# A change to a kernel

A Trainium2 kernel in raw Bass. Each change is traced through the code before it is run; then its result is given, and at the end why.

## The inputs

From the reference program:

~~~python
kernel_name = 'mk_hybrid_d1_jaxref_r8_b0eea7'
~~~

The reference program's inputs, by name, type and shape:

~~~text
L0_attn_a_x: float32 [4, 1024, 128]
L0_attn_a_Wv: float32 [128, 256]
L0_attn_a_bv: float32 [256]
L0_attn_a_Wg: float32 [128, 256]
L0_attn_a_bg: float32 [256]
L0_attn_a_Win: float32 [128, 128]
L0_attn_a_bin_: float32 [128]
L0_attn_a_Wout: float32 [256, 128]
L0_attn_a_bout: float32 [128]
L0_attn_a_g_qq: float32 [128]
L0_attn_a_b_qq: float32 [128]
L0_attn_a_g_qk: float32 [128]
L0_attn_a_b_qk: float32 [128]
L0_attn_a_g_lq: float32 [128]
L0_attn_a_b_lq: float32 [128]
L0_attn_a_g_lk: float32 [128]
L0_attn_a_b_lk: float32 [128]
L0_attn_b_q_w: float32 [16, 64, 128]
L0_attn_b_q_b: float32 [16, 1, 64]
L0_attn_b_k_w: float32 [16, 64, 128]
L0_attn_b_k_b: float32 [16, 1, 64]
L0_attn_b_v_w: float32 [16, 64, 128]
L0_attn_b_v_b: float32 [16, 1, 64]
L0_attn_b_l_w: float32 [128, 1024]
L0_attn_b_l_b: float32 [1, 128]
L0_ffn_Wr: float32 [128, 8]
L0_ffn_W1: float32 [8, 128, 512]
L0_ffn_b1: float32 [8, 512]
L0_ffn_W2: float32 [8, 512, 128]
L0_ffn_b2: float32 [8, 128]
~~~

## The kernel

This version passes the check below. Parts that the changes do not touch are left out, as marked.

~~~python
from contextlib import ExitStack
import concourse.bass as bass
from concourse import mybir
F32 = mybir.dt.float32
F32R = mybir.dt.float32r
BF16 = mybir.dt.bfloat16
U32 = mybir.dt.uint32
I32 = mybir.dt.int32
ALU = mybir.AluOpType
ACT = mybir.ActivationFunctionType
X_AXIS = mybir.AxisListType.X
P = 128
B = 4
S = 1024
T = S // P
HALF = 512
GROUP = 32
INNER = 256
EH = INNER // P
E = 8
CAP = int(S / E * 1.25)
HID = 512
HC = HID // P
SLOTS = E * CAP
ST = SLOTS // P
HEADS = 16
HD = 64
PAIRS = HEADS // 2
EPS = 1e-5
NEWTON = 3
SKIPPED = float(4 * B * SLOTS)
WQ, WQ2, WK, WV = 0, P, 2 * P, 3 * P
def bass_hybrid(nc, x, wv, bv, wg, win, wout, bout, cols_a, wr, w1, b1, w2, b2, wqkv, bqk, bvv, wl, bl, out):
    with ExitStack() as keep:
        def sb(name, shape, dt=F32, stack=keep):
            return stack.enter_context(nc.sbuf_tensor(name, shape, dt))
        def sem(name):
            return keep.enter_context(nc.semaphore(name))
        bank = keep.enter_context(nc.psum_tensor("bank", [P, 8, HALF], F32))
        xres = sb("xres", [P, B * T, P])
        xhat = sb("xhat", [P, T, P])
        xhat_r = sb("xhat_r", [P, T, P])
        xT = sb("xT", [P, S])
        xT_r = sb("xT_r", [P, S])
        ident = sb("ident", [P, P])
        stats = sb("stats", [P, B * T, 6])
        meanvar = sb("meanvar", [P, B * T, 2])
        rstd = sb("rstd", [P, B * T])
        half_var = sb("half_var", [P, B * T])
        varp = sb("varp", [P, B * T])
# ... lines 51 to 56 stand in the diff
        b2_sb = sb("b2_sb", [P, E])
        wr_sb = sb("wr_sb", [P, E])
        before = sb("before", [P, P], BF16)
        ones = sb("ones", [P, P], BF16)
        rev = sb("rev", [P, E])
        rowbase = sb("rowbase", [P, B, E])
        slot_no = sb("slot_no", [P, CAP])
        bl_sb = sb("bl_sb", [P, P])
        bout_sb = sb("bout_sb", [P, P])
        wl_sb = sb("wl_sb", [P, PAIRS, P])
        bqk_sb = sb("bqk_sb", [P, PAIRS, 3])
        bvv_sb = sb("bvv_sb", [P, PAIRS, P])
        wqkv_sb = sb("wqkv_sb", [P, PAIRS, 4 * P])
# ... lines 70 to 78 stand in the diff
        a_split = sem("a_split")
        c_bias = sem("c_bias")
        consts = sem("consts")
        magic_set = sem("magic_set")
        pool_step = sem("pool_step")
        dve_step = sem("dve_step")
        zeroed = sem("zeroed")
        la_xhat, la_tr, la_xT, la_hi, la_lo = (sem(n) for n in ("la_xhat", "la_tr", "la_xT", "la_hi", "la_lo"))
        lf_xhat, lf_tr, lf_xT = (sem(n) for n in ("lf_xhat", "lf_tr", "lf_xT"))
        la_rstd, lf_rstd = sem("la_rstd"), sem("lf_rstd")
        a_bias, a_lq = sem("a_bias"), sem("a_lq")
        a_xproj, a_gproj, a_vproj, a_lktr = sem("a_xproj"), sem("a_gproj"), sem("a_vproj"), sem("a_lktr")
        a_sq, a_sl, a_kv, a_o, a_out = sem("a_sq"), sem("a_sl"), sem("a_kv"), sem("a_o"), sem("a_out")
        a_xs, a_gs, a_v, a_lkt, a_usq = sem("a_xs"), sem("a_gs"), sem("a_v"), sem("a_lkt"), sem("a_usq")
        a_feat, a_vbias, a_u, a_at = sem("a_feat"), sem("a_vbias"), sem("a_u"), sem("a_at")
        a_state, a_gated, a_res = sem("a_state"), sem("a_gated"), sem("a_res")
        f_lg, f_pos, f_str, f_h, f_y, f_ytr = (sem(n) for n in ("f_lg", "f_pos", "f_str", "f_h", "f_y", "f_ytr"))
        f_sub, f_exp, f_m, f_idx = sem("f_sub"), sem("f_exp"), sem("f_m"), sem("f_idx")
        f_kept = sem("f_kept")
        f_xs, f_ha, f_ya, f_ys = (sem(n) for n in ("f_xs", "f_ha", "f_ya", "f_ys"))
        f_sc, f_ld, f_st, f_comb = (sem(n) for n in ("f_sc", "f_ld", "f_st", "f_comb"))
        f_ga = [sem("f_ga0"), sem("f_ga1")]
        f_gb = [sem("f_gb0"), sem("f_gb1")]
        c_dup = [sem("c_dup0"), sem("c_dup1")]
        c_proj, c_hi, c_pev = (sem(n) for n in ("c_proj", "c_hi", "c_pev"))
        c_low, c_high, c_phalf, g_half = sem("c_low"), sem("c_high"), sem("c_phalf"), sem("g_half")
        c_qk, c_max, c_exp, c_vs, c_av = (sem(n) for n in ("c_qk", "c_max", "c_exp", "c_vs", "c_av"))
        c_ctx = [sem("c_ctx0"), sem("c_ctx1")]
        c_out, c_res = sem("c_out"), sem("c_res")
        m_xhat, m_tr, m_xT = (sem(n) for n in ("m_xhat", "m_tr", "m_xT"))
        g_full, g_free, g_xhat, g_exp, g_chosen, g_idx = (sem(n) for n in ("g_full", "g_free", "g_xhat", "g_exp", "g_chosen", "g_idx"))
        g_sc, g_ld, g_st, g_comb = (sem(n) for n in ("g_sc", "g_ld", "g_st", "g_comb"))
        g_ga = [sem("g_ga0"), sem("g_ga1")]
        t_hi, t_lo, t_oh = sem("t_hi"), sem("t_lo"), sem("t_oh")
        t_own, t_ld, t_w, t_sum, t_res = (sem(n) for n in ("t_own", "t_ld", "t_w", "t_sum", "t_res"))
        stored = sem("stored")
        waits = sem("waits")
        def hold(engine, s, value):
            engine.wait_ge(s, value)
            engine.sem_inc(waits, 1)
        class Steps:
            def __init__(self, engine, s):
                self.engine, self.sem, self.n = engine, s, 0
            def wait(self):
                self.engine.wait_ge(self.sem, self.n)
            def done(self, ins):
                self.n = self.n + 1
                ins.then_inc(self.sem, 1)
            def then(self, ins):
                self.done(ins)
                self.wait()
        per_row = {
            a_xproj: 2, a_gproj: 4, a_vproj: 4, a_lktr: 2, a_sq: 2, a_sl: 2, a_kv: 4, a_o: 4, a_out: 2,
            a_xs: 2, a_gs: 4, a_v: 4, a_lkt: 2, a_usq: 2, a_feat: 3, a_lq: 1, a_vbias: 4, a_u: 2, a_at: 2, a_state: T - 1,
            a_gated: 4, a_res: 2,
            f_lg: 1, f_pos: 1, f_str: 3, f_h: E, f_y: E, f_ytr: 3, f_sub: 1, f_exp: 1, f_m: 1, f_idx: 1,
            f_xs: 3, f_ha: E, f_ya: E, f_ys: 3, f_ld: 16, f_st: 16, f_comb: 2 * T,
        }
        LN_ROUTE, LN_MAIN, LN_NEXT, LN_BESIDE = 0, 5, 2, 4
        N_ROUTE, N_MAIN = T, [3 * T, 3 * T, 0, 2 * T]
        def shift_vector(v, step, c0, done, n=T):
            c = slice(c0, c0 + n)
            step.wait()
            nc.vector.scalar_tensor_tensor(out=shift[:, c], in0=meanvar[:, c, 0], scalar=-1.0, in1=rstd[:, c],
                                           op0=ALU.mult, op1=ALU.mult).then_inc(done, 1)
        def a_stats_vector(v, step, row):
            stats_vector(v, step, N_MAIN[row], row, range(T))
            aggr_vector(v, step, N_MAIN[row])
        def second_rstd_vector(v, step):
            newton_vector(v, step, N_MAIN[1], NEWTON, True)
            shift_vector(v, step, N_MAIN[1], la_rstd)
        def route_rstd_vector(v, step, k):
            c0, n = (min(N_ROUTE, N_MAIN[k + 2]), 2 * T) if k + 2 < B else (N_ROUTE, T)
            if k > 0:
                v.wait_ge(lf_xhat, 2 * k)
                v.wait_ge(la_xhat, 2 * (k + 2))
            newton_vector(v, step, c0, NEWTON, True, n)
            shift_vector(v, step, c0, lf_rstd, n)
        def xhat_scalar(c0, b, xh, half, done):
            for t in range(4 * half, 4 * half + 4):
# ... lines 159 to 161 left out
        def a_rows_scalar(a, row):
# ... lines 163 to 167 left out
            for half in range(2):
                xhat_scalar(N_MAIN[row], row, xhat, half, la_xhat)
# ... lines 170 to 177 left out
        def last_norm_vector(v, step):
            k = B - 1
            stats_vector(v, step, 0, k, range(T))
# ... lines 181 to 187 left out
        def bias_gpsimd(p, row):
            xb = xres[:, row * T:(row + 1) * T, :]
            p.wait_ge(la_xhat, 2 * (row + 1))
            nc.gpsimd.tensor_tensor(xb, xb, bout_sb[:].unsqueeze(1).to_broadcast([P, T, P]), ALU.add).then_inc(a_bias, 1)
        def xT_scalar(a, row, bk):
            for h in range(2):
                c = slice(h * HALF, (h + 1) * HALF)
                a.wait_ge(la_tr, 2 * row + h + 1)
                nc.scalar.activation(xT[:, c], bank[:, bk + h, :], ACT.Copy).then_inc(la_xT, 1)
                a.wait_ge(la_xT, 2 * row + h + 1)
                nc.scalar.activation(xT_hi[:, c], xT[:, c], ACT.Copy).then_inc(la_hi, 1)
        def xT_lo_vector(v, row):
            for h in range(2):
                c = slice(h * HALF, (h + 1) * HALF)
                v.wait_ge(la_hi, 2 * row + h + 1)
                nc.vector.tensor_tensor(xT_lo[:, c], xT[:, c], xT_hi[:, c].bitcast(F32), ALU.subtract).then_inc(la_lo, 1)
# ... lines 204 to 215 left out
        def route_turn_scalar(a, k, bk):
            for h in range(2):
                a.wait_ge(lf_tr, 2 * k + h + 1)
                nc.scalar.activation(xT_r[:, h * HALF:(h + 1) * HALF], bank[:, bk + h, :], ACT.Copy).then_inc(lf_xT, 1)
# ... lines 220 to 263 left out
        def slots_tensor(pe, m, src, places):
            pe.wait_ge(f_ld, 16 * (m + 1))
            for bk, lo, hi in places:
                for i in range(lo, hi):
                    ins = nc.tensor.transpose(bank[:, bk, cols(i - lo)], src[:, i, :], ident[:])
# ... lines 269 to 317 left out
        def first_norm_scalar(a):
            def beside(e):
                if e == E:
                    for h in range(2):
                        c = slice(h * HALF, (h + 1) * HALF)
                        a.wait_ge(m_tr, h + 1)
                        nc.scalar.activation(xT[:, c], bank[:, LN_MAIN + h, :], ACT.Copy).then_inc(m_xT, 1)
# ... lines 325 to 328 left out
        def slots_scalar(a, m, places):
            for i, (bk, lo, hi) in enumerate(places):
                a.wait_ge(f_str, 3 * m + i + 1)
                nc.scalar.activation(xsT[:, lo * P:hi * P], bank[:, bk, 0:(hi - lo) * P], ACT.Copy).then_inc(f_xs, 1)
        def experts_scalar(a, m, beside, kept_st=None):
# ... lines 334 to 354 left out
            for i, (bk, lo, hi) in enumerate(TR):
                a.wait_ge(f_ytr, 3 * m + i + 1)
                nc.scalar.activation(slots_sb[:, lo:hi, :], bank[:, bk, 0:(hi - lo) * P].rearrange("p (t c) -> p t c", c=P),
                                     ACT.Copy).then_inc(f_ys, 1)
        def logits_vector(v, step, m, bk):
# ... lines 360 to 362 left out
            nc.vector.tensor_tensor(lg[:], logits, over_e(nmax[:]), ALU.subtract).then_inc(f_sub, 1)
# ... lines 364 to 382 left out
        def over_experts_gpsimd(step, dst, src, n, op):
            a, b = halves_4[:, 0:n, :], halves_2[:, 0:n, :]
            step.then(nc.gpsimd.tensor_tensor(a, src[:, :, 0:4], src[:, :, 4:8], op))
            step.then(nc.gpsimd.tensor_tensor(b, a[:, :, 0:2], a[:, :, 2:4], op))
            step.then(nc.gpsimd.tensor_tensor(dst.unsqueeze(2), b[:, :, 0:1], b[:, :, 1:2], op))
# ... lines 388 to 414 left out
        def combine_tiles(v, step, m, b, k, tiles):
# ... lines 416 to 422 left out
            for t in tiles:
                xr = xres[:, bass.ds(b * T + t, 1), :].rearrange("p a c -> p (a c)")
# ... lines 425 to 490 left out
        wa_sb = sb("wa_sb", [P, P + 2 * INNER], stack=stage_a)
        wa_hi, wa_lo = (sb(n, [P, P + 2 * INNER], F32R, stack=stage_a) for n in ("wa_hi", "wa_lo"))
        WG, WVA = P, P + INNER
        wout_sb = sb("wout_sb", [P, EH, P], stack=stage_a)
        bv_sb = sb("bv_sb", [P, INNER], stack=stage_a)
        ca = sb("ca", [P, 11], stack=stage_a)
# ... lines 497 to 509 left out
        def a_tensor(pe, row, route=None, places=None, turn=False, slots=None):
            r = row + 1
            for h in range(2):
                pe.wait_ge(la_hi, 2 * row + h + 1)
                x_hi, x_lo, o = xT_hi[:, cols(h, HALF)], xT_lo[:, cols(h, HALF)], bank[:, 1 - h, :]
                nc.tensor.matmul(o, wa_hi[:, 0:P], x_hi, start=True, stop=False)
                nc.tensor.matmul(o, wa_lo[:, 0:P], x_hi, start=False, stop=False)
                pe.wait_ge(la_lo, 2 * row + h + 1)
                nc.tensor.matmul(o, wa_hi[:, 0:P], x_lo, start=False, stop=True).then_inc(a_xproj, 1)
# ... lines 519 to 521 left out
            for e in range(EH):
                c = slice(WG + e * P, WG + (e + 1) * P)
                for h in range(2):
                    x_hi, x_lo, o = xT_hi[:, cols(h, HALF)], xT_lo[:, cols(h, HALF)], bank[:, 4 - 2 * e + h, :]
                    nc.tensor.matmul(o, wa_hi[:, c], x_hi, start=True, stop=False)
                    nc.tensor.matmul(o, wa_lo[:, c], x_hi, start=False, stop=False)
                    nc.tensor.matmul(o, wa_hi[:, c], x_lo, start=False, stop=True).then_inc(a_gproj, 1)
            pe.wait_ge(a_res, 2 * r)
            for t in range(T):
# ... lines 531 to 533 left out
                nc.tensor.matmul(o, x_hi, wa_hi[:, WVA:], start=True, stop=False)
                nc.tensor.matmul(o, x_hi, wa_lo[:, WVA:], start=False, stop=False)
                ins = nc.tensor.matmul(o, x_lo, wa_hi[:, WVA:], start=False, stop=True)
# ... lines 537 to 595 left out
        def a_scalar(a, row, route=None, turn=False):
            r = row + 1
            for h in range(2):
                a.wait_ge(a_xproj, 2 * r + h + 1)
                nc.scalar.activation(base[:, cols(h, HALF)], bank[:, 1 - h, :], ACT.Silu, bias=ca[:, 2:3]).then_inc(a_xs, 1)
            for e in range(EH):
                for h in range(2):
                    a.wait_ge(a_gproj, 4 * r + 2 * e + h + 1)
                    nc.scalar.activation(gateT[:, e, cols(h, HALF)], bank[:, 4 - 2 * e + h, :], ACT.Silu,
                                         bias=ca[:, e:e + 1]).then_inc(a_gs, 1)
            a.wait_ge(a_xs, 2 * r + 2)
            nc.scalar.activation(lqT[:], base[:], ACT.Identity, bias=ca[:, 8:9], scale=ca[:, 7:8]).then_inc(a_lq, 1)
            for k in range(4):
                a.wait_ge(a_vbias, 4 * r + k + 1)
                nc.scalar.activation(vact[:, 2 * k:2 * k + 2, :], vact[:, 2 * k:2 * k + 2, :], ACT.Silu).then_inc(a_v, 1)
            for h in range(2):
                a.wait_ge(a_lktr, 2 * r + h + 1)
                nc.scalar.activation(lk[:, 4 * h:4 * h + 4, :], bank[:, 4 + h, :].rearrange("p (t c) -> p t c", c=P),
                                     ACT.Copy).then_inc(a_lkt, 1)
# ... lines 615 to 627 left out
        def a_residual_vector(v, row):
            r = row + 1
            v.wait_ge(a_bias, row + 1)
            for h in range(2):
                v.wait_ge(a_out, 2 * r + h + 1)
                xr = xres[:, row * T + 4 * h:row * T + 4 * h + 4, :]
                nc.vector.tensor_tensor(xr, bank[:, 6 + h, :].rearrange("p (t c) -> p t c", c=P), xr, ALU.add).then_inc(a_res, 1)
            hold(v, a_res, 2 * r + 2)
        def a_vector(v, step, row, route=None, places=None):
# ... lines 637 to 643 left out
            if route is not None:
                stats_vector(v, step, N_ROUTE, route, range(T))
                aggr_vector(v, step, N_ROUTE)
            v.wait_ge(a_xs, 2 * r + 2)
            for dst, c in ((lkT, 9), (qkT, 5), (qqT, 3)):
                nc.vector.tensor_scalar(dst[:], base[:], ca[:, c:c + 1], ca[:, c + 1:c + 2], ALU.mult, ALU.add).then_inc(a_feat, 1)
# ... lines 650 to 718 left out
        PJ = (6, 7)
# ... lines 720 to 806 left out
        def out_vector(v, pi, n, src):
# ... lines 808 to 811 left out
            xr = xres[:, b * T + 4 * n:b * T + 4 * n + 4, :]
            xr = xr.rearrange("p (b t) c -> p b t c", b=2)
            nc.vector.tensor_tensor(xr, src.rearrange("p b (t c) -> p b t c", c=P), xr, ALU.add).then_inc(c_res, 1)
        def qk_evac(a, pi, k, src):
# ... lines 816 to 819 left out
            dst = (kst if k < 2 else qst)[par][:, cols(k % 2, HALF)].rearrange("p (b c) -> p b c", c=HALF // 2)
            c, scale = ((2, 1.0), (2, 1.0), (0, HD ** -0.5), (1, HD ** -0.5))[k]
            nc.scalar.activation(dst, src, ACT.Identity, bias=bqk_sb[:, row, c:c + 1], scale=scale).then_inc(c_hi, 1)
        def v_evac(v, pi, k, src):
            v.wait_ge(c_proj, 6 * pi + k + 1)
            nc.vector.tensor_tensor(vst[pi % 2][:, 4 * (k - 4):4 * (k - 3), :].rearrange("p (b t) c -> p b t c", b=2),
                                    src.rearrange("p b (t c) -> p b t c", c=P),
# ... lines 827 to 892 left out
        def ctx_high_scalar(a, pi):
# ... lines 894 to 896 left out
            nc.scalar.activation(ctxT[pi % 2][:, cols(1, HALF)], bank[:, CX[1], :], ACT.Copy).then_inc(c_ctx[1], 1)
# ... lines 898 to 932 left out
        def turned(bk, lo, hi, src, r):
            for t in range(lo, hi):
                for c in range(2):
                    ins = nc.tensor.matmul(bank[rows(c), bk, cols(2 * t + r, HD)], src(t)[rows(r), rows(c)], ident[rows(r), rows(r)],
# ... lines 937 to 980 left out
        def chunk_scalar(a, g):
            b = g // STEPS
            n, kind, i = CHUNK[g]
            src = bank[:, PJ[1], :]
# ... lines 985 to 991 left out
            if kind == "xr":
                nc.scalar.activation(xT_r[:, cols(i, HALF)], src, ACT.Copy).then_inc(g_free, 1)
            elif kind == "ln":
                nc.scalar.activation(xTs[(b + 1) % 2][:, cols(i, HALF)], src, ACT.Copy).then_inc(g_free, 1)
            elif kind == "slots":
                lo, hi = TR[i][1:]
                nc.scalar.activation(xsT[:, lo * P:hi * P], src[:, 0:(hi - lo) * P], ACT.Copy).then_inc(g_free, 1)
            elif kind == "answers":
                lo, hi = TR[i][1:]
                nc.scalar.activation(slots_sb[:, lo:hi, :], src[:, 0:(hi - lo) * P].rearrange("p (t c) -> p t c", c=P),
                                     ACT.Copy).then_inc(g_free, 1)
            elif kind == "up":
                e = i // 2
                for c in range(2):
                    col = e * HC + 2 * (i % 2) + c
                    ins = nc.scalar.activation(hT[:, e % 2, 2 * (i % 2) + c, :], src[:, cols(c, CAP)], ACT.Relu, bias=b1_sb[:, col:col + 1])
                ins.then_inc(g_free, 1)
            else:
                nc.scalar.activation(yT[:, cols(i, CAP)], src[:, 0:CAP], ACT.Identity, bias=b2_sb[:, i:i + 1]).then_inc(g_free, 1)
        def row_of(b, t):
            return xres[:, b * T + t, :]
        def stats_vector(v, step, c0, b, tiles):
            for t in tiles:
                step.done(nc.vector.bn_stats(stats[:, c0 + t, :], row_of(b, t)))
# ... lines 1016 to 1020 left out
        def newton_vector(v, step, c0, rounds, first, n=T):
# ... lines 1022 to 1024 left out
            if first:
# ... lines 1026 to 1028 left out
                step.then(nc.vector.tensor_tensor(y.bitcast(I32), magic[:, c], z.bitcast(I32), ALU.subtract))
# ... lines 1030 to 1033 left out
        def xhat_vector(v, c0, b, xh, half, done):
            for t in range(4 * half, 4 * half + 4):
                c = c0 + t
                ins = nc.vector.tensor_scalar(xh[:, t, :], row_of(b, t), meanvar[:, c, 0:1], rstd[:, c:c + 1], ALU.subtract, ALU.mult)
            ins.then_inc(done, 1)
        def c_norm_vector(v, step, b, piece):
            c0 = T
            if piece < 2:
                stats_vector(v, step, c0, b, range(4 * piece, 4 * piece + 4))
# ... lines 1043 to 1054 left out
            else:
                xb = xres[:, b * T:(b + 1) * T, :]
                v.wait_ge(m_xhat, 2 * (b + 1))
                step.done(nc.vector.tensor_tensor(xb, xb, bl_sb[:].unsqueeze(1).to_broadcast([P, T, P]), ALU.add))
        def f_norm_vector(v, step, b, piece):
            fb, c0 = (b - 1) % B, 0
            if piece < 2:
                if b > 0:
                    v.wait_ge(c_res, 2 * (PAIRS * b - 1) + 1 + piece)
                stats_vector(v, step, c0, fb, range(4 * piece, 4 * piece + 4))
# ... lines 1065 to 1076 left out
        def f_route_vector(v, step, b, piece):
# ... lines 1078 to 1086 left out
            if piece == 0:
                v.wait_ge(g_full, n_lg + 1)
                step.then(nc.vector.tensor_reduce(nmax[:], logits, X_AXIS, ALU.max))
                nc.vector.tensor_tensor(lg[:], logits, over_e(nmax[:]), ALU.subtract).then_inc(g_free, 1)
# ... lines 1091 to 1128 left out
        def first_combine_vector(v, step, fb, k, tiles):
# ... lines 1130 to 1134 left out
            src = yg if fb == 1 else yg2
            for t in tiles:
                c = k * T + t
                nc.vector.scalar_tensor_tensor(out=row_of(fb, t), in0=src[:, k, t, :], scalar=wtok_ring[:, fb, c:c + 1], in1=row_of(fb, t),
# ... lines 1139 to 1313 left out
        def store_out(sp, b):
            sp.dma_start(out[b * S:(b + 1) * S, :].rearrange("(t p) c -> p t c", p=P),
                         xres[:, b * T:(b + 1) * T, :]).then_inc(stored, 16)
# ... lines 1317 to 1339 left out
        def first_gathers(p):
            for fb, dst, done, g0 in ((1, yg, f_ga, 1), (2, yg2, f_gb, 9)):
                hold(p, f_comb, 2 * T * 2)
                hold(p, f_st, 16 * (fb + 2))
                for k in range(2):
                    for t in range(T):
# ... lines 1346 to 1348 left out
                        nc.gpsimd.indirect_dma_start(out=dst[:, k, t, :], out_offset=None, in_=yslots[:, :],
# ... lines 1350 to 1395 left out
        def split_last(p, step):
            hold(p, lf_xhat, 2 * B)
            for h in range(2):
# ... lines 1399 to 1401 left out
                nc.gpsimd.tensor_tensor(xh_lo[:, t, :], xhat_r[:, t, :], xh_hi[:, t, :].bitcast(F32), ALU.subtract).then_inc(t_lo, 1)
# ... lines 1403 to 1415 left out
            step.done(nc.gpsimd.tensor_scalar(skip[:], kept[:], -SKIPPED, SKIPPED, ALU.mult, ALU.add))
            step.then(nc.gpsimd.tensor_tensor(owner[:, :, :, 1], ptop[:], kept[:], ALU.mult))
            step.then(nc.gpsimd.tensor_tensor(skip[:], rowf[:], skip[:], ALU.add))
            p.wait_ge(g_sc, 256 * B)
            nc.gpsimd.tensor_copy(row_s[:], skip[:]).then_inc(f_idx, 1)
            hold(p, f_idx, B + 1)
            for k in range(2):
                for t in range(T):
                    nc.gpsimd.indirect_dma_start(out=owners[:, :], out_offset=bass.IndirectOffsetOnAxis(ap=row_s[:, k, t:t + 1], axis=0),
                                                 in_=owner[:, k, t, :], in_offset=None,
                                                 bounds_check=B * SLOTS - 1, oob_is_err=False).then_inc(t_own, 16)
        def spread_vector(v, step, m, b):
            v.wait_ge(f_pos, m + 1)
            pos = bank[:, 1, 0:T * E].rearrange("p (t e) -> p t e", e=E)
            step.done(nc.vector.tensor_scalar(keepmat[:], pos, float(CAP), None, ALU.is_lt))
            nc.vector.tensor_scalar(tmp[:], pos, float(CAP - 1), None, ALU.min).then_inc(f_kept, 1)
            step.then(nc.vector.tensor_tensor(key[:], oh[:, 0], oh[:, 1], ALU.add))
            step.then(nc.vector.tensor_tensor(kept_e[:], keepmat[:], key[:], ALU.mult))
            v.wait_ge(f_kept, B)
            step.then(nc.vector.scalar_tensor_tensor(out=place[:], in0=tmp[:], scalar=1.0, in1=kept_e[:], op0=ALU.add, op1=ALU.mult))
            for t in range(T):
                nc.vector.tensor_tensor(oh_t[t].rearrange("p (e c) -> p e c", c=CAP), slot_no[:].unsqueeze(1).to_broadcast([P, E, CAP]),
                                        place[:, t, :].unsqueeze(2).to_broadcast([P, E, CAP]), ALU.is_equal).then_inc(t_oh, 1)
        def weights_vector(v, m):
            v.wait_ge(f_str, 3 * (m + 1))
            v.wait_ge(t_hi, 3)
            v.wait_ge(t_ld, 16)
            for i in range(ST):
                nc.vector.tensor_scalar(answer_w[:, i, :], token_no[:], slot_owner[:, i, 0:1], slot_owner[:, i, 1:2],
                                        ALU.is_equal, ALU.mult).then_inc(t_w, 1)
        def answers_tensor(pe, m):
            def product(i, t):
                return nc.tensor.matmul(bank[:, t // 4, cols(t % 4)], answer_w[:, i, cols(t)], slots_sb[:, i, :],
                                        start=(i == 0 and t % 4 == 0), stop=(i == ST - 1 and t % 4 == 3))
            for n, (bk, lo, hi) in enumerate(TR[:2]):
                pe.wait_ge(f_ys, 3 * m + n + 1)
                for i in range(lo, hi):
                    pe.wait_ge(t_w, i + 1)
                    for t in range(T):
                        product(i, t)
            pe.wait_ge(f_ys, 3 * (m + 1))
            pe.wait_ge(t_w, ST)
            for t in range(T):
                for i in range(TR[2][1], ST):
                    ins = product(i, t)
                if t % 4 == 3:
                    ins.then_inc(t_sum, 1)
        def answers_vector(v):
            for h in range(2):
                v.wait_ge(t_sum, h + 1)
                xr = xres[:, (B - 1) * T + 4 * h:(B - 1) * T + 4 * h + 4, :]
                nc.vector.tensor_tensor(xr, bank[:, h, :].rearrange("p (t c) -> p t c", c=P), xr, ALU.add).then_inc(t_res, 1)
        def spread_tensor(pe, m):
            pe.wait_ge(t_lo, 2)
            for t in range(T):
                pe.wait_ge(t_oh, t + 1)
                for bk, lo, hi in SPREAD:
                    for part in (xh_hi, xh_lo):
                        ins = nc.tensor.matmul(bank[:, bk, 0:(hi - lo) * P], part[:, t, :],
                                               oh_t[t][:, lo * P:hi * P],
                                               start=(t == 0 and part is xh_hi), stop=(t == T - 1 and part is xh_lo))
                    if t == T - 1:
                        ins.then_inc(f_str, 1)
        def last_norm_tensor(pe):
            def beside(e):
                if e == 2:
                    route_turn_tensor(pe, B - 1, LN_ROUTE)
                    logits_tensor(pe, B - 1, LN_ROUTE)
                if e == 5:
                    positions(pe, B, POS_F)
            return beside
        def last_norm_scalar(a):
            def beside(e):
                if e == 2:
                    route_turn_scalar(a, B - 1, LN_ROUTE)
                if e == 3:
                    probs_scalar(a, B)
            return beside
        stage_t.close()
        block = keep.enter_context(nc.Block())
# ... lines 1496 to 1504 stand in the diff
            sp.dma_start(xres[:, T:, :], xv[:, T:, :]).then_inc(load_x, 16)
            sp.dma_start(wr_sb[:], wr).then_inc(load_r, 16)
            sp.dma_start(bl_sb[:], bl.partition_broadcast(P)).then_inc(load_f, 16)
            sp.dma_start(b1_sb[:], b1).then_inc(load_f, 16)
            sp.dma_start(b2_sb[:], b2).then_inc(load_f, 16)
            sp.dma_start(wl_sb[:], wl).then_inc(load_f, 16)
            sp.wait_ge(zeroed, ZEROED)
            sp.dma_start(w1_sb[:], w1.rearrange("e p h -> p e h")).then_inc(load_f, 16)
            sp.dma_start(w2_sb[:], w2.rearrange("e (c p) n -> p e c n", p=P)).then_inc(load_f, 16)
            sp.dma_start(wqkv_sb[:], wqkv).then_inc(load_c, 16)
            sp.dma_start(bqk_sb[:], bqk).then_inc(load_c, 16)
            sp.dma_start(bvv_sb[:], bvv.partition_broadcast(P)).then_inc(load_c, 16)
            load_slots(sp, 1, 0)
            hold(sp, a_res, 2 * (B + 1))
            for m, dst in ((2, slots2), (3, slots3)):
                if m == 3:
                    store_slots(sp, 1, 0)
                hold(sp, f_sc, 256 * m)
                hold(sp, f_ld, 16 * m)
                sp.dma_start(dst, xslots[(m - 1) * SLOTS:m * SLOTS, :].rearrange("(i p) c -> p i c", p=P)).then_inc(f_ld, 16)
            store_slots(sp, 2, 1)
            store_slots(sp, 3, 2)
            c_sync(sp)
            store_slots(sp, B, B - 2)
            hold(sp, t_own, 256)
            sp.dma_start(slot_owner[:], owners[(B - 1) * SLOTS:B * SLOTS, :].rearrange("(i p) c -> p i c", p=P)).then_inc(t_ld, 16)
            for h in range(2):
                hold(sp, t_res, h + 1)
                r = slice((B - 1) * S + h * HALF, (B - 1) * S + (h + 1) * HALF)
                sp.dma_start(out[r, :].rearrange("(t p) c -> p t c", p=P),
                             xres[:, (B - 1) * T + 4 * h:(B - 1) * T + 4 * h + 4, :]).then_inc(stored, 16)
            hold(sp, g_comb, 2 * T * B)
            store_out(sp, B - 2)
            sp.wait_ge(stored, 16 * (B + 1))
        @block.gpsimd
# ... lines 1540 to 1545 stand in the diff
            step.done(nc.gpsimd.memset(ones[:], 1.0))
            step.done(nc.gpsimd.memset(m_quad[:], 0.0))
            step.done(nc.gpsimd.memset(m_lin[:], 0.0))
            step.done(nc.gpsimd.iota(rev[:], [[-1, E]], base=E, channel_multiplier=0, allow_small_or_imprecise_dtypes=True))
            step.done(nc.gpsimd.iota(slot_no[:], [[1, CAP]], base=1, channel_multiplier=0, allow_small_or_imprecise_dtypes=True))
            step.done(nc.gpsimd.iota(rowbase[:], [[SLOTS, B], [CAP, E]], base=0, channel_multiplier=0,
                                     allow_small_or_imprecise_dtypes=True))
            step.wait()
            step.then(nc.gpsimd.affine_select(out=ident[:], in_=ident[:], compare_op=ALU.is_equal, fill=0.0, base=0,
                                              pattern=[[-1, P]], channel_multiplier=1))
            step.then(nc.gpsimd.affine_select(out=before[:], in_=before[:], compare_op=ALU.is_gt, fill=0.0, base=0,
                                              pattern=[[1, P]], channel_multiplier=-1))
            for g in range(P // GROUP):
                r = slice(g * GROUP, (g + 1) * GROUP)
                step.then(nc.gpsimd.memset(m_quad[r, r], float(INNER) ** -0.5))
                if g < P // GROUP - 1:
                    step.then(nc.gpsimd.memset(m_lin[r, (g + 1) * GROUP:P], 1.0))
                step.then(nc.gpsimd.affine_select(out=m_quad[r, r], in_=m_quad[r, r], compare_op=ALU.is_ge, fill=0.0, base=0,
                                                  pattern=[[1, GROUP]], channel_multiplier=-1))
# ... lines 1565 to 1571 stand in the diff
            nc.gpsimd.dma_start(owners.rearrange("(p i) c -> p (i c)", p=P), xhat_r[:, 0, 0:B * SLOTS * 2 // P]).then_inc(zeroed, 16)
            p.wait_ge(zeroed, ZEROED)
            for row in range(1, 3):
                bias_gpsimd(p, row)
            place_gpsimd(p, step, 1)
            scatter_in_attention(p, 1, 3)
            scatter_in_next(p, 1)
            place_gpsimd(p, step, 2)
            scatter_in_attention(p, 2)
            for i in range(3):
                beside_expert(p, i)
                scatter(p, 2, [13 + i])
            place_gpsimd(p, step, 3)
            hold(p, f_idx, 4)
            for i in range(8):
                beside_expert(p, 3 + i)
                scatter(p, 3, [2 * i, 2 * i + 1])
            gather(p, step, 1, 0)
            c_gpsimd(p)
            split_last(p, step)
            owners_gpsimd(p, step)
# ... lines 1593 to 1601 stand in the diff
            a_scalar(a, 3, 2)
            a.wait_ge(load_f, 96)
            slots_scalar(a, 1, TR)
            experts_scalar(a, 1, lambda e: None)
            slots_scalar(a, 2, SPREAD)
            experts_scalar(a, 2, lambda e: None, 16 * 2)
            slots_scalar(a, 3, SPREAD)
            experts_scalar(a, 3, first_norm_scalar(a), 16 * 3)
            c_scalar(a)
            slots_scalar(a, B, TR[:2] + [(0, *TR[2][1:])])
            experts_scalar(a, B, last_norm_scalar(a))
            slots_scalar(a, B + 1, SPREAD)
            experts_scalar(a, B + 1, lambda e: None, 16 * (B + 1))
# ... lines 1615 to 1631 stand in the diff
            a_vector(v, step, 3, 2, 1)
            kept_vector(v, step, 3, POS_F)
            combine_vector(v, step, 1, 0)
            v.wait_ge(la_tr, 2 * B)
            for piece in range(7):
                c_norm_vector(v, step, 0, piece)
            c_vector(v, step)
            last_norm_vector(v, step)
            logits_vector(v, step, B, LN_ROUTE)
            choose_vector(v, step, B)
            spread_vector(v, step, B, B - 1)
            weights_vector(v, B + 1)
            f_combine_vector(v, step, B, 0, range(T))
            answers_vector(v)
            f_combine_vector(v, step, B, 1, range(T))
        @block.tensor
# ... lines 1648 to 1654 stand in the diff
            a_tensor(pe, 3, 2, 1, slots=1)
            pe.wait_ge(load_f, 96)
            pe.wait_ge(f_sub, 4)
            experts_tensor(pe, 1, third_places_tensor(pe), (a_res, 10))
            pe.wait_ge(f_kept, 3)
            slots_tensor(pe, 2, slots2, SPREAD)
            experts_tensor(pe, 2, lambda e: None)
            slots_tensor(pe, 3, slots3, SPREAD)
            experts_tensor(pe, 3, first_norm_tensor(pe))
            c_tensor(pe)
            experts_tensor(pe, B, last_norm_tensor(pe), (c_res, 2 * NPAIRS))
            spread_tensor(pe, B)
            experts_tensor(pe, B + 1, lambda e: None)
            answers_tensor(pe, B + 1)
ZEROED = 16 * (2 * (B * ST // T) + 1)
def kernel(**inputs):
    import numpy as np
    import concourse.bacc as bacc
    from concourse.bass_utils import run_bass_kernel_spmd
    def get(name):
        return np.asarray(inputs["L0_" + name])
    def attn(name):
        return get("attn_a_" + name)
    cols_a = np.stack([*attn("bg").reshape(EH, P), attn("bin_")] +
                      [attn(n) for n in ("g_qq", "b_qq", "g_qk", "b_qk", "g_lq", "b_lq", "g_lk", "b_lk")], axis=1)
    def pairs(c, swap):
        w, b = get(f"attn_b_{c}_w").reshape(PAIRS, 2, HD, P), get(f"attn_b_{c}_b").reshape(PAIRS, 2, HD)
        w, b = (w[:, ::-1], b[:, ::-1]) if swap else (w, b)
        return w.reshape(PAIRS, P, P).transpose(2, 0, 1), b.reshape(PAIRS, P).T
    parts = [pairs(c, swap) for c, swap in (("q", False), ("q", True), ("k", False), ("v", False))]
    wqkv = np.stack([w for w, b in parts], axis=2).reshape(P, PAIRS, 4 * P)
    bqk = np.stack([b for w, b in parts[:3]], axis=2)
    arrays = {
        "x": attn("x").reshape(B * S, P), "wv": attn("Wv"), "bv": attn("bv"), "wg": attn("Wg"), "win": attn("Win"),
        "wout": attn("Wout"), "bout": attn("bout"), "cols_a": cols_a, "wr": get("ffn_Wr"), "w1": get("ffn_W1"),
        "b1": get("ffn_b1").reshape(E * HC, P).T, "w2": get("ffn_W2"), "b2": get("ffn_b2").T,
        "wqkv": wqkv, "bqk": bqk, "bvv": get("attn_b_v_b").reshape(PAIRS, P),
        "wl": get("attn_b_l_w").T.reshape(PAIRS, P, P).transpose(1, 0, 2), "bl": get("attn_b_l_b").reshape(P),
    }
    arrays = {n: np.ascontiguousarray(a) for n, a in arrays.items()}
    nc = bacc.Bacc("TRN2", target_bir_lowering=False, num_devices=1)
    args = {n: nc.dram_tensor("in_" + n, a.shape, mybir.dt.from_np(a.dtype), kind="ExternalInput").ap() for n, a in arrays.items()}
    result = nc.dram_tensor("out_x", (B * S, P), F32, kind="ExternalOutput").ap()
    bass_hybrid(nc, **args, out=result)
    r = run_bass_kernel_spmd(nc, [{"in_" + n: a for n, a in arrays.items()}], core_ids=[0])
    return r.results[0]["out_x"].reshape(B, S, P)
~~~

## The check

Each version is built for the chip and then run in the instruction-level simulator with its race detector on. The run must end, and the outputs must be finite and agree with the reference within bounds. A version can fail by a data race, a semaphore race, a deadlock, NaN or inf, wrong values, a read of memory that it has not written, or a refusal by the build. The simulator fills memory that was never written with NaN and refuses most reads of bytes that still belong to an earlier tile.

## Change 1, to the kernel above

~~~diff
--- before.py
+++ after.py
@@ -51,6 +51,8 @@
         newton = sb("newton", [P, B * T])
         shift = sb("shift", [P, B * T])
         magic = sb("magic", [P, B * T], I32)
+        warm = sb("warm", [P, 1])
+        warmed = sem("warmed")
         w1_sb = sb("w1_sb", [P, E, HID])
         w2_sb = sb("w2_sb", [P, E, HC, P])
         b1_sb = sb("b1_sb", [P, E * HC])
@@ -70,9 +72,10 @@
         xslots = nc.dram_tensor("xslots", [B * SLOTS, P], F32, kind="Internal").ap()
         owners = nc.dram_tensor("owners", [B * SLOTS, 2], F32, kind="Internal").ap()
         yslots = nc.dram_tensor("yslots", [B * SLOTS, P], F32, kind="Internal").ap()
-        load_x0 = sem("load_x0")
+        load_x0 = [sem("load_x00"), sem("load_x01")]
         load_x = sem("load_x")
         load_a = sem("load_a")
+        load_w = sem("load_w")
         load_f = sem("load_f")
         load_r = sem("load_r")
         load_c = sem("load_c")
@@ -1496,9 +1499,11 @@
         @block.sync
         def _(sp):
             xv = x.rearrange("(t p) c -> p t c", p=P)
-            sp.dma_start(xres[:, 0:T, :], xv[:, 0:T, :]).then_inc(load_x0, 16)
-            for dst, src in ((wa_sb[:, 0:P], win), (wa_sb[:, WG:WVA], wg), (wa_sb[:, WVA:], wv), (ca[:], cols_a)):
-                sp.dma_start(dst, src).then_inc(load_a, 16)
+            for h in range(2):
+                sp.dma_start(xres[:, 4 * h:4 * h + 4, :], xv[:, 4 * h:4 * h + 4, :]).then_inc(load_x0[h], 16)
+            for dst, src in ((wa_sb[:, 0:P], win), (wa_sb[:, WG:WVA], wg), (wa_sb[:, WVA:], wv)):
+                sp.dma_start(dst, src).then_inc(load_w, 16)
+            sp.dma_start(ca[:], cols_a).then_inc(load_a, 16)
             sp.dma_start(bout_sb[:], bout.partition_broadcast(P)).then_inc(load_a, 16)
             sp.dma_start(bv_sb[:], bv.partition_broadcast(P)).then_inc(load_a, 16)
             sp.dma_start(wout_sb[:], wout.rearrange("(e p) c -> p e c", p=P)).then_inc(load_a, 16)
@@ -1540,6 +1545,7 @@
         def _(p):
             step = Steps(p, pool_step)
             nc.gpsimd.memset(magic[:], 0x5f3759df).then_inc(magic_set, 1)
+            nc.gpsimd.memset(warm[:], 0.0).then_inc(magic_set, 1)
             step.done(nc.gpsimd.memset(xhat_r[:], 0.0))
             step.done(nc.gpsimd.memset(ident[:], 1.0))
             step.done(nc.gpsimd.memset(before[:], 1.0))
@@ -1565,7 +1571,11 @@
             for s, count in per_row.items():
                 p.sem_inc(s, count)
             p.sem_inc(consts, 1)
-            p.wait_ge(load_a, 112)
+            p.wait_ge(load_w, 48)
+            p.wait_ge(a_split, 1)
+            nc.gpsimd.tensor_tensor(wa_lo[:], wa_sb[:], wa_hi[:].bitcast(F32), ALU.subtract).then_inc(a_split, 1)
+            p.wait_ge(load_a, 64)
+            p.wait_ge(la_lo, 2)
             bias_gpsimd(p, 0)
             for slots, i in [(d, i) for d in (xslots, yslots) for i in range(B * ST // T)]:
                 nc.gpsimd.dma_start(slots[i * S:(i + 1) * S, :].rearrange("(t p) c -> p t c", p=P), xhat_r[:]).then_inc(zeroed, 16)
@@ -1593,9 +1603,13 @@
             c_gather(p, B, range(2))
         @block.scalar
         def _(a):
+            a.wait_ge(magic_set, 2)
+            nc.scalar.activation(warm[:], warm[:], ACT.Silu).then_inc(warmed, 1)
+            a.wait_ge(load_w, 48)
+            nc.scalar.activation(wa_hi[:], wa_sb[:], ACT.Copy).then_inc(a_split, 1)
             a.wait_ge(consts, 1)
             xT_scalar(a, 0, LN_MAIN)
-            a.wait_ge(load_a, 112)
+            a.wait_ge(load_a, 64)
             a_scalar(a, 0, None, True)
             a_scalar(a, 1, 0, True)
             a_scalar(a, 2, 1, True)
@@ -1615,17 +1629,16 @@
         @block.vector
         def _(v):
             v.wait_ge(magic_set, 1)
-            v.wait_ge(load_x0, 16)
             step = Steps(v, dve_step)
-            stats_vector(v, step, N_MAIN[0], 0, range(T))
+            for h in range(2):
+                v.wait_ge(load_x0[h], 16)
+                stats_vector(v, step, N_MAIN[0], 0, range(4 * h, 4 * h + 4))
             aggr_vector(v, step, N_MAIN[0])
             newton_vector(v, step, N_MAIN[0], NEWTON, True)
             for half in range(2):
                 xhat_vector(v, N_MAIN[0], 0, xhat, half, la_xhat)
             v.wait_ge(consts, 1)
-            v.wait_ge(load_a, 112)
-            step.then(nc.vector.tensor_copy(wa_hi[:], wa_sb[:]))
-            nc.vector.tensor_tensor(wa_lo[:], wa_sb[:], wa_hi[:].bitcast(F32), ALU.subtract).then_inc(a_split, 1)
+            v.wait_ge(load_a, 64)
             a_vector(v, step, 0)
             a_vector(v, step, 1, 0)
             a_vector(v, step, 2, 1, 0)
@@ -1648,7 +1661,7 @@
         def _(pe):
             pe.wait_ge(consts, 1)
             a_turn_tensor(pe, 0, LN_MAIN)
-            pe.wait_ge(a_split, 1)
+            pe.wait_ge(a_split, 2)
             a_tensor(pe, 0, turn=True)
             a_tensor(pe, 1, 0, turn=True)
             a_tensor(pe, 2, 1, 0, turn=True)
~~~

### Trace

1. The diff, hunk by hunk.
   - Hunk 1: new SBUF `warm` [P,1] F32 and semaphore `warmed`.
   - Hunk 2: `load_x0` becomes a list of two semaphores; new semaphore `load_w`.
   - Hunk 3: the row-0 load of `xres` is split in two DMAs; the three weight loads count on `load_w`; `ca` and the later loads count on `load_a`.
   - Hunk 4: Pool memsets `warm` and increments `magic_set` a second time.
   - Hunk 5: Pool waits `load_w` 48 and `a_split` 1, writes `wa_lo`, increments `a_split`, then waits `load_a` 64 and `la_lo` 2 before `bias_gpsimd(p, 0)`.
   - Hunk 6: ScalarE does a warm Silu in place, then writes `wa_hi` from `wa_sb`.
   - Hunk 7: VectorE waits per half for x and drops its split of the weights.
   - Hunk 8: TensorE waits `a_split` 2 rather than 1.

2. Counts of the loads. The old `wait_ge(load_a, 112)` is seven DMAs: win, wg, wv, ca, bout, bv, wout. Three move to `load_w`, 3 × 16 = 48. Four stay: ca, bout, bv, wout, 4 × 16 = 64. Both new thresholds are full totals, so they do not depend on which DMA finishes first. The Trainium skill says of DMA that only the full count means the data has landed, and the two totals meet that.

3. The x halves. For h=0 the DMA writes `xres[:, 0:4, :]`, for h=1 `xres[:, 4:8, :]`; T=8, so slots 0 to 7 are covered. VectorE waits `load_x0[0]` 16, then runs `stats_vector` over tiles 0..3, then `load_x0[1]` 16 and tiles 4..7. `row_of(0, t)` is `xres[:, t, :]`, so every tile is awaited. `stats_vector` calls only `step.done` per tile, eight in all as before; `step.n` agrees. Other first readers of row 0 are `xhat_vector` (same engine, after both waits) and `bias_gpsimd(p, 0)`, which waits `la_xhat` 2, incremented after all xhat reads. That chain also implies that both loads landed. Does any left-out line still name `load_x0` as a single semaphore? The old printed uses are the DMA and VectorE's wait, both changed; the middle is shared by both versions and shows no other use.

4. `magic_set`: is there a semaphore race? Pool issues two memsets, `magic` then `warm`, each +1. VectorE waits `magic_set` ≥ 1; ScalarE waits ≥ 2. The value 1 can be met by the first increment only if completions on the same engine are ordered. The Trainium skill's GPSIMD page says that consecutive Pool instructions are no barrier between cores: a core starts N+1 as soon as its share of N is done. Completion needs all eight cores, each of which handles its instructions in sequence, so instruction N+1 cannot be complete on all eight before N is complete on all eight. The increments therefore arrive in program order. The passing code uses the same form: several `step.done` increments on one semaphore from one engine, and intermediate waits on them, such as `t_oh` with `t + 1` from VectorE, or `t_lo` from Pool. The wait for 1 is met by the magic memset.

5. Warm-up on ScalarE. `warm` is memset before, by Pool, and ScalarE waits 2 for it: no unwritten read. Silu(0)=0, finite. In and out are the same [P,1] range of one instruction. `warmed` is incremented to 1 and never awaited; an unawaited increment creates no wait to race. The activation without a given bias takes the same form as the other Silu in `a_scalar` on `vact`, which gives no bias either. `then_inc` on it is legal.

6. `wa_hi` on ScalarE. `wa_hi` is F32R [P, 640], `wa_sb` F32. The operation is `ACT.Copy`, as `xT_scalar` does for `xT_hi`, which is read with `.bitcast(F32)` and fed to matmuls as F32R; `xT_hi`'s declaration is left out. The type pair is thereby already used on this engine. Rounding: the split gives hi + lo = w up to lo's own rounding whichever way hi rounds, so values remain. ScalarE awaited `load_w` 48, so all three column ranges 0:128, 128:384, 384:640 have been written.

7. `wa_lo` on Pool. Output F32R, inputs F32 and `wa_hi` bitcast F32, all in SBUF; the subtract with F32R bitcast appears in `split_last` on Pool: `nc.gpsimd.tensor_tensor(xh_lo..., xh_hi[:, t, :].bitcast(F32), ALU.subtract)`. Pool waits `a_split` 1, the ScalarE copy's completion, and `load_w` 48. Increment to 2 follows on completion. The first increment is ordered before the second by Pool's wait, so a wait for 1 is met only by ScalarE's, and TensorE's wait for 2 covers both. Does stage_a memory overlap anything at this time? `wa_hi`, `wa_lo`, `wa_sb` sit in `stage_a`, which the first program uses; a prior owner at the start does not exist, and later owners come after row 3's matmuls, unchanged. The reader of `wa_sb` is now Pool and ScalarE instead of VectorE. A later tenant of `wa_sb`'s bytes on some engine must be ordered after Pool's read; TensorE's wait for 2 followed by a row's matmuls chains that read ahead of everything that depends on stage a's results.

8. The per_row bumps. Pool runs `p.sem_inc(s, count)` over `per_row` and then `consts`. `a_split`, `la_lo`, `load_w` are not keys. ScalarE now runs the warm-up and the `wa_hi` copy before `a.wait_ge(consts, 1)`; neither touches a per_row semaphore. VectorE still waits `consts`.

9. The removed VectorE block had `step.then` on the copy, a step count of one; `step.n` counts at run time of the builder, so later waits shift with it. The removed `wait_ge(load_a, 112)` on VectorE covered win, wg, wv too; VectorE now reads `ca`, `bv_sb`, covered by 64. ScalarE reads `ca`, covered by 64. TensorE reads `wout_sb` only in left-out lines; before, its chain was `a_split` from VectorE after `load_a` 112. Now `a_split` 2 implies only `load_w` 48. Does the wout matmul get the order elsewhere? The output projection consumes gated values (`a_gated`, VectorE or another engine), produced after `a_gs` from ScalarE, which follows ScalarE's `load_a` 64. The matmul cannot have its gated operand without that chain. Order holds transitively.

10. Is there a deadlock at `p.wait_ge(la_lo, 2)`? `la_lo` is incremented by `xT_lo_vector(v, 0)`, after `la_hi` by ScalarE, after `la_tr` by TensorE's `a_turn_tensor(pe, 0, ...)`, after xhat and `consts`. Pool has issued `consts` already. ScalarE reaches `xT_scalar` after `load_w` 48, from sync. VectorE's place for `xT_lo_vector` is left out, presumably in `a_vector(v, step, 0)`, whose start needs `load_a` 64 from sync. Nothing before it needs Pool's bias: `a_bias` is awaited in `a_residual_vector`, after the projections. Sync waits `zeroed` only after all of `load_a`, `load_x`, and `load_r`. TensorE's `a_split` 2 needs Pool's `wa_lo`, which precedes the `la_lo` wait. In row 0 TensorE's xproj waits `la_lo`, so this increment must come before row 0's output. No cycle. `la_lo` ≥ 2 is from row 0's two halves only, ordered on VectorE; later increments need row 0's progress.

11. Later waits that leaned on Pool's `load_a` 112: `bias_gpsimd` needs `bout_sb`, covered by 64. Pool's zero DMAs read `xhat_r`, memset by step, awaited by the `step.wait` earlier. The DMA split of x and the 4 bytes a partition of `warm` are small; two semaphores net of `load_x0`, plus `load_w` and `warmed`, add three. The printed list is near 150 with about 120 names, below the 256 that the Trainium skill gives, though left-out lines and reserved ones cannot be summed.

12. Forecast: the riskiest new access is `wout_sb` on TensorE without a direct `load_a` chain, closed by ScalarE's `a.wait_ge(load_a, 64)` ahead of `a_gs`. The next is `wa_lo` on Pool, closed by `p.wait_ge(a_split, 1)` and TensorE's wait for 2. No fault is met on the printed lines, and the version is expected to pass.

Verdict before the run: it passes the check (chance of passing: 85 in 100).

### Result

The version passed the check. It also gave the right result on a Trainium2 chip.

## Why change 1 passed

A near version failed with a semaphore race:

~~~text
SemaphoreRace: DVE (I-4051) waits for semaphore $101 load_x0 >= 16, which can be met by SP (I-52) (incremented it to 16) and also by SP (I-53) (incremented it to 32): on hardware the wait may pass after either.
~~~

From that version to this one:

~~~diff
--- before.py
+++ after.py
@@ -73,5 +73,5 @@
         owners = nc.dram_tensor("owners", [B * SLOTS, 2], F32, kind="Internal").ap()
         yslots = nc.dram_tensor("yslots", [B * SLOTS, P], F32, kind="Internal").ap()
-        load_x0 = sem("load_x0")
+        load_x0 = [sem("load_x00"), sem("load_x01")]
         load_x = sem("load_x")
         load_a = sem("load_a")
@@ -1501,5 +1501,5 @@
             xv = x.rearrange("(t p) c -> p t c", p=P)
             for h in range(2):
-                sp.dma_start(xres[:, 4 * h:4 * h + 4, :], xv[:, 4 * h:4 * h + 4, :]).then_inc(load_x0, 16)
+                sp.dma_start(xres[:, 4 * h:4 * h + 4, :], xv[:, 4 * h:4 * h + 4, :]).then_inc(load_x0[h], 16)
             for dst, src in ((wa_sb[:, 0:P], win), (wa_sb[:, WG:WVA], wg), (wa_sb[:, WVA:], wv)):
                 sp.dma_start(dst, src).then_inc(load_w, 16)
@@ -1632,5 +1632,5 @@
             step = Steps(v, dve_step)
             for h in range(2):
-                v.wait_ge(load_x0, 16 * (h + 1))
+                v.wait_ge(load_x0[h], 16)
                 stats_vector(v, step, N_MAIN[0], 0, range(4 * h, 4 * h + 4))
             aggr_vector(v, step, N_MAIN[0])
~~~

The place where the change could most easily have broken is the split load of row 0 of `xres`. Two DMAs from the sync queue are in flight together, and VectorE starts its statistics after the first half. The line that keeps it right is `.then_inc(load_x0[h], 16)`, paired with `v.wait_ge(load_x0[h], 16)`: each half has its own semaphore, so a value of 16 can come only from that half's DMA.

The near version put both DMAs on one `load_x0` and waited `16 * (h + 1)`. Its message names DVE (I-4051) waiting for `load_x0 >= 16`, which SP (I-52) or SP (I-53) can meet. Nothing orders the two completions, so the wait for the first half could pass on the second half's increments.

The rule is in the message and in the Trainium skill's DMA page: two DMAs in flight that share one semaphore can fill each other's count, so each in-flight slot that is awaited separately needs its own. The semaphores `load_w` and `load_a`, also shared, are safe here because the printed waits ask for the full totals, 48 (three DMAs) and 64 (four DMAs). The near version was not run on a chip as far as is printed; this version gave the right result there.

The trace in hindsight. The forecast was right. Step 3 holds the deciding pairing of each half with its own semaphore, but does not say that a shared count would race; step 2 states the full-total rule. Step 12 instead named `wout_sb` as riskiest.

Step 10's "Sync waits `zeroed` only after all of `load_a`, `load_x`, and `load_r`" is true but incomplete: four `load_f` loads are issued before that wait too. Its conclusion stands.

Step 4's examples are loose: `t_oh` and `t_lo` are counted by a direct `then_inc`, not by `step.done`, and the one printed wait on `t_lo` is for 2, which the printed lines do not show to be an intermediate value. `t_oh` with `t + 1` bears out the point.

Steps 9 and 10 rested on left-out lines: the bodies that read `wout_sb` and `bv_sb`, and the call of `xT_lo_vector` ("presumably"). Step 11 guessed at the semaphore total, and its "near 150" is false: the printed declarations come to 115 after the change, 112 before it. The pass settles these doubts for the build and simulator.

To carry over. When one DMA is split so that a consumer can start on the first part, check that each part awaited separately has its own semaphore; a shared one is safe only when the wait asks for the full total, or when the second DMA's increments are ordered after the wait or after the first DMA's increments.
